# Attention batch I/O in halves, deferred weight stores, reordered output projection, and packed expert ids in the MoE stage

A Trainium2 kernel in raw Bass, reviewed for correctness before it was run.

## The reference

~~~python
import numpy as np
import jax
import jax.numpy as jnp
def _softmax(x, axis=-1):
    return jax.nn.softmax(x, axis=axis)
def _gelu(x):
    return jax.nn.gelu(x, approximate=True)
def _silu(x):
    return jax.nn.silu(x)
def _sigmoid(x):
    return jax.nn.sigmoid(x)
def _layernorm(x, axis=-1, eps=1e-05):
    m = jnp.mean(x, axis=axis, keepdims=True)
    v = jnp.var(x, axis=axis, keepdims=True)
    return (x - m) / jnp.sqrt(v + eps)
def _scatter_add(tgt, idx, src, axis=0):
    return tgt.at[idx].add(src)
def _segment_sum(src, seg, n):
    return jax.ops.segment_sum(src, seg, n)
kernel_name = 'mk_adaln_d1_jaxref_r8_dc4506'
def setup_inputs(seed: int=0):
    np.random.seed(seed)
    _w = jnp.asarray
    def _L0_attn_setup():
        import jax, jax.numpy as jnp
        import numpy as np
        HEADS = 16
        KV_HEADS = 4
        DIM_HEAD = 128
        DIM = 256
        ROPE_BASE = 10000.0
        def rotate_half(t):
            t1, t2 = jnp.split(t, 2, axis=-1)
            return jnp.concatenate((-t2, t1), axis=-1)
        def apply_rotary(t, cos, sin):
            return t * cos + rotate_half(t) * sin
        key = jax.random.key(seed)
        ks = jax.random.split(key, 6)
        b, n = (4, 128)
        s = 1.0 / np.sqrt(DIM)
        x = jax.random.normal(ks[0], (b, n, DIM), dtype=jnp.float32)
        Wq = jax.random.normal(ks[1], (DIM, HEADS * DIM_HEAD), dtype=jnp.float32) * s
        Wk = jax.random.normal(ks[2], (DIM, KV_HEADS * DIM_HEAD), dtype=jnp.float32) * s
        Wv = jax.random.normal(ks[3], (DIM, KV_HEADS * DIM_HEAD), dtype=jnp.float32) * s
        Wo = jax.random.normal(ks[4], (HEADS * DIM_HEAD, DIM), dtype=jnp.float32) * s
        head_scale = 1.0 + 0.02 * jax.random.normal(ks[5], (1, HEADS, 1, 1), dtype=jnp.float32)
        return {'x': x, 'Wq': Wq, 'Wk': Wk, 'Wv': Wv, 'Wo': Wo, 'head_scale': head_scale}
    _L0_attn_in = _L0_attn_setup()
    def _L0_ffn_setup():
        import jax, jax.numpy as jnp
        import numpy as np
        TOP_K = 4
        key = jax.random.key(seed)
        ks = jax.random.split(key, 5)
        H, I, E = (256, 96, 32)
        s = 0.02
        return {'hidden_states': jax.random.normal(ks[0], (1, 128, H), jnp.float32), 'router_w': jax.random.normal(ks[1], (E, H), jnp.float32) * s, 'gate_w': jax.random.normal(ks[2], (E, I, H), jnp.float32) * s, 'up_w': jax.random.normal(ks[3], (E, I, H), jnp.float32) * s, 'down_w': jax.random.normal(ks[4], (E, H, I), jnp.float32) * s}
    _L0_ffn_in = _L0_ffn_setup()
    _L0_c = _w((lambda *s: np.random.randn(*s).astype(np.float32) * 0.05)(4, 256))
    _L0_wmod = _w((lambda *s: np.random.randn(*s).astype(np.float32) * 0.05)(256, 6 * 256) * 256 ** (-0.5))
    _d = {'L0_attn_x': _L0_attn_in['x'], 'L0_attn_Wq': _L0_attn_in['Wq'], 'L0_attn_Wk': _L0_attn_in['Wk'], 'L0_attn_Wv': _L0_attn_in['Wv'], 'L0_attn_Wo': _L0_attn_in['Wo'], 'L0_attn_head_scale': _L0_attn_in['head_scale'], 'L0_ffn_router_w': _L0_ffn_in['router_w'], 'L0_ffn_gate_w': _L0_ffn_in['gate_w'], 'L0_ffn_up_w': _L0_ffn_in['up_w'], 'L0_ffn_down_w': _L0_ffn_in['down_w'], 'L0_c': _L0_c, 'L0_wmod': _L0_wmod}
    _x0 = _d['L0_attn_x']
    _d['L0_attn_x'] = jax.random.normal(jax.random.fold_in(jax.random.key(seed), 1), (4, 1024, 256), dtype=_x0.dtype)
    del _x0
    return _d
def reference(L0_attn_x, L0_attn_Wq, L0_attn_Wk, L0_attn_Wv, L0_attn_Wo, L0_attn_head_scale, L0_ffn_router_w, L0_ffn_gate_w, L0_ffn_up_w, L0_ffn_down_w, L0_c, L0_wmod):
    def _L0_attn_ref(x, Wq, Wk, Wv, Wo, head_scale):
        import jax, jax.numpy as jnp
        import numpy as np
        HEADS = 16
        KV_HEADS = 4
        DIM_HEAD = 128
        DIM = 256
        ROPE_BASE = 10000.0
        def rotate_half(t):
            t1, t2 = jnp.split(t, 2, axis=-1)
            return jnp.concatenate((-t2, t1), axis=-1)
        def apply_rotary(t, cos, sin):
            return t * cos + rotate_half(t) * sin
        b, n, _ = x.shape
        q = (x @ Wq).reshape(b, n, HEADS, DIM_HEAD).transpose(0, 2, 1, 3)
        k = (x @ Wk).reshape(b, n, KV_HEADS, DIM_HEAD).transpose(0, 2, 1, 3)
        v = (x @ Wv).reshape(b, n, KV_HEADS, DIM_HEAD).transpose(0, 2, 1, 3)
        inv_freq = 1.0 / ROPE_BASE ** (jnp.arange(0, DIM_HEAD, 2, dtype=jnp.float32) / DIM_HEAD)
        freqs = jnp.arange(n, dtype=jnp.float32)[:, None] * inv_freq[None, :]
        emb = jnp.concatenate((freqs, freqs), axis=-1)
        cos, sin = (jnp.cos(emb), jnp.sin(emb))
        q = apply_rotary(q, cos, sin)
        k = apply_rotary(k, cos, sin)
        rep = HEADS // KV_HEADS
        k = jnp.repeat(k, rep, axis=1)
        v = jnp.repeat(v, rep, axis=1)
        scale = 1.0 / jnp.sqrt(jnp.array(DIM_HEAD, dtype=x.dtype))
        scores = jnp.einsum('bhid,bhjd->bhij', q, k) * scale
        causal = jnp.tril(jnp.ones((n, n), dtype=bool))
        scores = jnp.where(causal, scores, jnp.finfo(scores.dtype).min)
        attn = jax.nn.softmax(scores, axis=-1)
        out = jnp.einsum('bhij,bhjd->bhid', attn, v)
        out = out * head_scale
        out = out.transpose(0, 2, 1, 3).reshape(b, n, HEADS * DIM_HEAD)
        return out @ Wo
    def _L0_ffn_ref(hidden_states, router_w, gate_w, up_w, down_w):
        import jax, jax.numpy as jnp
        import numpy as np
        TOP_K = 4
        B, S, H = hidden_states.shape
        E = router_w.shape[0]
        x = hidden_states.reshape(-1, H)
        logits = x @ router_w.T
        probs = jax.nn.softmax(logits.astype(jnp.float32), axis=-1)
        rw, sel = jax.lax.top_k(probs, TOP_K)
        rw = rw / jnp.sum(rw, axis=-1, keepdims=True)
        rw = rw.astype(x.dtype)
        def body(acc, expert):
            gw, uw, dw, e = expert
            w_tok = jnp.sum(jnp.where(sel == e, rw, 0.0), axis=-1)
            h = jax.nn.silu(x @ gw.T) * (x @ uw.T)
            y = h @ dw.T
            return (acc + w_tok[:, None] * y, None)
        acc0 = jnp.zeros_like(x)
        out, _ = jax.lax.scan(body, acc0, (gate_w, up_w, down_w, jnp.arange(E)))
        return out.reshape(B, S, H)
    x = L0_attn_x
    mod = (_silu(L0_c) @ L0_wmod).reshape(L0_c.shape[0], 6, 1, -1)
    sa, ca, ga, sb, cb, gb = (mod[:, 0], mod[:, 1], mod[:, 2], mod[:, 3], mod[:, 4], mod[:, 5])
    ga = (2 * (ga >= 0) - 1) * jnp.maximum(jnp.abs(ga), 0.25)
    gb = (2 * (gb >= 0) - 1) * jnp.maximum(jnp.abs(gb), 0.25)
    h = _layernorm(x, axis=-1) * (1 + ca) + sa
    x = x + ga * _L0_attn_ref(h, L0_attn_Wq, L0_attn_Wk, L0_attn_Wv, L0_attn_Wo, L0_attn_head_scale)
    h = _layernorm(x, axis=-1) * (1 + cb) + sb
    x = x + gb * _L0_ffn_ref(h, L0_ffn_router_w, L0_ffn_gate_w, L0_ffn_up_w, L0_ffn_down_w)
    return x
_drawn_inputs = setup_inputs
def setup_inputs(seed=0):
    import zlib
    import numpy as np
    out = dict(_drawn_inputs(seed))
    spreads = {}
    factors = {'L0_attn_head_scale': 8.0,
     'L0_ffn_router_w': 8.0,
     'L0_ffn_gate_w': 8.0,
     'L0_ffn_up_w': 8.0,
     'L0_ffn_down_w': 8.0}
    for name, (base, spread) in spreads.items():
        noise = np.random.default_rng([zlib.crc32(name.encode()), seed]).standard_normal(out[name].shape)
        drawn = base * np.exp(spread * noise) if base else spread * noise
        out[name] = jnp.asarray(drawn.astype(out[name].dtype))
    for name, factor in factors.items():
        out[name] = (out[name] * factor).astype(out[name].dtype)
    return out
~~~

## The kernel before

This version passed the check below.

Parts that the change does not touch are left out, as marked.

~~~python
from contextlib import ExitStack
import concourse.bass as bass
from concourse import mybir
ALU = mybir.AluOpType
ACT = mybir.ActivationFunctionType
AX_X = mybir.AxisListType.X
F32 = mybir.dt.float32
F32R = mybir.dt.float32r
BF16 = mybir.dt.bfloat16
U32 = mybir.dt.uint32
P = 128
B, N, D = 4, 1024, 256
H, KV, DH = 16, 4, 128
G = H // KV
T = N // P
KD = D // P
CH = 4
CW = CH * P
NTILE = KV * T
UNITS = KV * (T // CH)
WQ = (G + 2) * DH
WG = KD * WQ + G * D
KCOL, VCOL = G * DH, (G + 1) * DH
EPS = 1e-5
ONE = 1
PROJ = ["K", "V", "Q0", "Q1", "Q2", "Q3"]
def projected_in(n):
    if n // CH + 1 >= UNITS or n % CH == CH - 1:
        return []
    return PROJ[2 * (n % CH):2 * (n % CH) + 2]
def scores_at(n, j):
    nj = n % T + 1
    return [h for h in range(G) if h * max(nj - 1, 1) // G == j] if n + 1 < NTILE else []
def tile_order(n):
    nj, proj, unit, order = n % T + 1, projected_in(n), n // CH + 1, []
    before = projected_in(n - 1) if n else []
    if n:
        order.append(("split out", n - 1))
    for j in range(nj):
        order.append(("turn", j))
        if j == 0 and before and (n - 1) % T + 1 < 3:
            order.append(("rotate", before[0], (n - 1) // CH + 1))
        if j == min(1, nj - 1) and before:
            order.append(("rotate", before[1], (n - 1) // CH + 1))
        order += [("scores", h) for h in scores_at(n, j)]
        if j == 0 and proj:
            order.append(("project", proj[0], unit))
        if n and j == min(1, nj - 1):
            order.append(("out", n - 1, 0))
        if n and j == min(2, nj - 1):
            order.append(("out", n - 1, 1))
        if j == nj - 1 and nj >= 3 and proj:
            order.append(("rotate", proj[0], unit))
        if j:
            order.append(("values", j - 1))
    if proj:
        order.append(("project", proj[1], unit))
    return order + [("values", nj - 1)]
LAST_OUT = [("out", NTILE - 1, 0), ("out", NTILE - 1, 1)]
NRING = 3
def ring_fills():
    fills = [("norm", t) for t in range(T)] + [("project", p, 0) for p in PROJ]
    for n in range(NTILE):
        for step in tile_order(n):
            if step[0] == "turn":
                fills.append(("turn", n, step[1]))
            elif step[0] in ("project", "out"):
                fills.append(step)
    return fills + LAST_OUT
FILLS = ring_fills()
FILL = {what: k for k, what in enumerate(FILLS)}
NROT = UNITS * (G + 1)
NPROJ = UNITS * len(PROJ)
NPT = T + KV * T * (T + 1) // 2
NPV = NPT - T
NS = NTILE * G
# ... lines 77 to 83 left out
def attention(nc, x, wq, wk, wv, wo, hscale, c, wmod, cos, sin, ident, causal, rows_dram, modp, wsplit, x1, ident_sb):
    with ExitStack() as ctx:
        def sb(name, shape, dt=F32):
            return ctx.enter_context(nc.sbuf_tensor(name, shape, dt))
        def sem(name):
            return ctx.enter_context(nc.semaphore(name))
# ... lines 90 to 120 left out
        s_ps = ctx.enter_context(nc.psum_tensor("s_ps", [P, 2, N], F32))
        ring = ctx.enter_context(nc.psum_tensor("ring", [P, NRING, 512], F32))
        o_ps = ctx.enter_context(nc.psum_tensor("o_ps", [P, 512], F32))
        f32 = lambda ap: ap.bitcast(F32)
        wsplit_stored = [sem("wsplit_stored0"), sem("wsplit_stored1")]
        prepare(nc, ctx, sb, sem, wq, wk, wv, wo, hscale, c, wmod, cos, sin, ident, causal, wsplit,
                probs, wbuf, cos_sb, sin_sb, causal_sb, identb_sb, hs_sb, mhalf, eps, ident_sb, ga, rows_dram, modp,
                xacc, raw, swapped, rot, ysum, s_ps, ring, o_ps, wsplit_stored)
        w_loaded = [sem("w_loaded0"), sem("w_loaded1")]
        x_loaded = sem("x_loaded")
        x1_stored = sem("x1_stored")
        stats_done = sem("stats_done")
        mean_done = sem("mean_done")
        var_eps = sem("var_eps")
        rstd_done = sem("rstd_done")
        z_done = sem("z_done")
        pt_filled = sem("pt_filled")
        pt_emptied = sem("pt_emptied")
        pthi_done = sem("pthi_done")
        hhi_done = sem("hhi_done")
# ... lines 141 to 161 left out
        gate_go = sem("gate_go")
        gated = sem("gated")
        acc_done = sem("acc_done")
        def wqkv(par, half, k, col, width):
            return wbuf[:, par, half, k * WQ + col:k * WQ + col + width]
        def wo_part(par, half, h):
            return wbuf[:, par, half, KD * WQ + h * D:KD * WQ + (h + 1) * D]
        def bank(*what):
            return ring[:, FILL[what] % NRING]
        def rot_dest(p, unit, half):
            kv, c = divmod(unit, T // CH)
            if p == "K":
                return kbuf[:, kv % 2, half, c * CW:(c + 1) * CW]
            return qbuf[:, unit % 2, half, int(p[1]), :]
        block = ctx.enter_context(nc.Block())
        @block.sync
        def _(sp):
            sp.sem_inc(x1_stored, ONE)
            for g in range(2):
                sp.sem_inc(w_loaded[g], 16)
            with sp.Fori(0, B) as b:
                sp.wait_ge(x1_stored, ONE + b * 16)
                sp.dma_start(xacc[:], x[bass.ds(b, 1), :, :].rearrange("o (t p) d -> p (o t) d", p=P)).then_inc(x_loaded, 16)
                def swap(p, unit):
                    r = rot_index(p, unit)
                    sp.wait_ge(raw_done, ONE + b * NROT + r + 1)
                    sp.dma_start(swapped[0:64, r % 2, :], raw[64:128, r % 2, :]).then_inc(swap_done[r % 2], 16)
                    sp.dma_start(swapped[64:128, r % 2, :], raw[0:64, r % 2, :]).then_inc(swap_done[r % 2], 16)
                def reload(kv):
                    sp.wait_ge(out_filled, b * 2 * NTILE + 2 * (kv + 1) * T)
                    sp.wait_ge(wsplit_stored[kv % 2], 32)
                    sp.dma_start(wbuf[:, kv % 2].rearrange("p s w -> p (s w)").bitcast(F32),
                                 wsplit[(kv + 2) % KV]).then_inc(w_loaded[kv % 2], 16)
                for p in PROJ:
                    if p != "V":
                        swap(p, 0)
                for n in range(NTILE):
                    for p in projected_in(n):
                        if p != "V":
                            swap(p, n // CH + 1)
                    if n and n % T == 0:
                        reload(n // T - 1)
                reload(KV - 1)
                sp.wait_ge(acc_done, ONE + b * T + T)
                sp.dma_start(x1[bass.ds(b, 1), :, :].rearrange("o (t p) d -> p (o t) d", p=P), xacc[:]).then_inc(x1_stored, 16)
            sp.wait_ge(x1_stored, ONE + 16 * B)
            for g in range(2):
                sp.wait_ge(w_loaded[g], 16 * (1 + 2 * B))
        @block.tensor
        def _(pe):
            for started in (pv_done, pt_filled):
                pe.sem_inc(started, ONE)
            def three(out, a, w, start, stop):
                pe.matmul(out, a(0), w(0), start=start, stop=False)
                pe.matmul(out, a(0), w(1), start=False, stop=False)
                return pe.matmul(out, a(1), w(0), start=False, stop=stop)
            with pe.Fori(0, B) as b:
# ... lines 219 to 233 left out
                def project(p, unit):
# ... lines 235 to 237 left out
                    pe.wait_ge(w_loaded[kv % 2], b * 32 + 16 * (kv // 2 + 1))
                    pe.wait_ge(hlo_done, ONE + b * T + CH * (c + 1))
                    if p == "V":
                        for t in range(CH):
# ... lines 242 to 272 left out
                def values(n, j):
                    a, kv = pt_index(n, j), n // T
                    if j == 0:
                        pe.wait_ge(olo_done, ONE + b * NTILE + n)
                        pe.wait_ge(vlo_done, b * UNITS + n // CH + 1)
                    pe.wait_ge(pt_emptied, ONE + b * NPT + a + 1)
                    three(o_ps[:, :], lambda f: vbuf[:, kv % 2, f, j, :], lambda f: pt[:, a % 2, f, :],
# ... lines 280 to 386 left out
        def _(dve):
            for started in (pt_emptied, linv_done, olo_done, rot_done, sum_done):
                dve.sem_inc(started, ONE)
            with dve.Fori(0, B) as b:
                def rot_cos(p, unit):
# ... lines 392 to 402 left out
                    dve.tensor_tensor(rot[:, r % 2, :], raw[:, r % 2, :], cos_sb[:, c * CW:(c + 1) * CW],
                                      ALU.mult).then_inc(cos_done, 1)
                def rot_sum(p, unit):
                    if p == "V":
# ... lines 407 to 410 left out
                    dve.tensor_tensor(rot[:, r % 2, :], rot[:, r % 2, :], swapped[:, r % 2, :],
                                      ALU.add).then_inc(rot_done, 1)
                def row_max(n, h):
                    s, w = n * G + h, (n % T + 1) * P
                    dve.wait_ge(scores_done, b * NS + s + 1)
                    dve.tensor_reduce(negmax[:, s % 4:s % 4 + 1], s_ps[:, s % 2, 0:w], AX_X, ALU.max,
                                      negate=True).then_inc(max_done, 1)
                def turned_low(n, j):
                    a = pt_index(n, j)
# ... lines 420 to 428 left out
                def sum_out(n, half):
                    dve.wait_ge(out_filled, b * 2 * NTILE + 2 * n + half + 1)
                    dve.wait_ge(rrow_done, b * NTILE + n + 1)
                    for q in range(G // 2):
                        h, y = half * (G // 2) + q, bank("out", n, half)[:, q * D:(q + 1) * D]
                        t, r = ysum[:, n % T, :], rrow[:, n % 2, half * (G // 2) + q:half * (G // 2) + q + 1]
                        if n < T and h == 0:
                            dve.wait_ge(acc_done, ONE + b * T)
                            dve.tensor_scalar(t, y, r, None, ALU.mult).then_inc(sum_done, 1)
                        else:
                            dve.wait_ge(sum_done, ONE + b * NTILE * G + n * G + h)
                            dve.scalar_tensor_tensor(out=t, in0=y, scalar=r, in1=t, op0=ALU.mult, op1=ALU.add).then_inc(sum_done, 1)
                dve.wait_ge(x_loaded, b * 16 + 16)
                for t in range(T):
                    dve.bn_stats(stats[:, t, :], xacc[:, t, :]).then_inc(stats_done, 1)
                dve.wait_ge(stats_done, b * T + T)
                dve.memset(mark[:], 0.0)
                for t in range(T):
                    dve.bn_aggr(mv[:, t, :], stats[:, t, :]).then_inc(mean_done, 1)
                dve.wait_ge(rstd_done, b + 1)
                def shift(t):
                    dve.wait_ge(pt_filled, ONE + b * NPT + t + 1)
                    dve.wait_ge(hlo_done, ONE + b * T + max(t - 1, 0))
                    for k in range(KD):
# ... lines 453 to 456 left out
                for t in range(T):
                    dve.wait_ge(pt_filled, ONE + b * NPT + max(t - 1, 0))
                    dve.tensor_scalar(z[:, t % 2, :], xacc[:, t, :], mv[:, t, 0:1], rstd[:, 1, t:t + 1],
                                      ALU.subtract, ALU.mult).then_inc(z_done, 1)
                    if t:
                        shift(t - 1)
# ... lines 463 to 490 left out
        def _(pool):
            for started in (acc_done, hlo_done, rotlo_done):
                pool.sem_inc(started, ONE)
            with pool.Fori(0, B) as b:
                def rot_sin(p, unit):
# ... lines 496 to 500 left out
                    pool.tensor_tensor(swapped[:, r % 2, :], swapped[:, r % 2, :], sin_sb[:, c * CW:(c + 1) * CW],
                                       ALU.mult).then_inc(sin_done, 1)
                def rot_low(p, unit):
                    if p == "V":
# ... lines 505 to 509 left out
                def scale_rows(n):
# ... lines 511 to 513 left out
                    pool.tensor_tensor(rrow[:, n % 2, :], linv[:, n % 2, :], hs_sb[:, kv * G:(kv + 1) * G],
                                       ALU.mult).then_inc(rrow_done, 1)
                def add_out(n):
                    t = n % T
                    pool.wait_ge(sum_done, ONE + b * NTILE * G + (n + 1) * G)
                    pool.sem_inc(gate_go, 1)
                    pool.tensor_tensor(ysum[:, t, :], ysum[:, t, :], ga[:, bass.ds(b, 1), :].rearrange("p o d -> p (o d)"),
                                       ALU.mult).then_inc(gated, 1)
                    pool.wait_ge(gated, b * T + t + 1)
                    pool.tensor_tensor(xacc[:, t, :], xacc[:, t, :], ysum[:, t, :], ALU.add).then_inc(acc_done, 1)
                pool.wait_ge(x_loaded, b * 16 + 16)
                pool.wait_ge(mean_done, b * T + T)
                pool.tensor_tensor(rstd[:, 0, :], mv[:, :, 1], eps[:], ALU.add).then_inc(var_eps, 1)
                pool.wait_ge(var_eps, b + 1)
                pool.tensor_tensor(rstd[:, 1, :], rstd[:, 0, :], mhalf[:], ALU.pow).then_inc(rstd_done, 1)
                for t in range(T):
                    pool.wait_ge(hhi_done, b * T + t + 1)
                    pool.tensor_tensor(ht[:, 1, :, t * P:(t + 1) * P], hf[:, t % 2], f32(ht[:, 0, :, t * P:(t + 1) * P]),
                                       ALU.subtract).then_inc(hlo_done, 1)
                for q, p in enumerate(PROJ):
# ... lines 534 to 547 left out
def prepare(nc, ctx, sb, sem, wq, wk, wv, wo, hscale, c, wmod, cos, sin, ident, causal, wsplit,
# ... lines 549 to 577 left out
    with block_cm as block:
        @block.sync
        def _(sp):
# ... lines 581 to 589 left out
            def load_group(n):
# ... lines 591 to 594 left out
                for k in range(KD):
                    dst = wraw[g][:, k * WQ:(k + 1) * WQ]
                    rows = slice(k * P, (k + 1) * P)
                    sp.dma_start(dst[:, 0:KCOL], wq[rows, kv * KCOL:(kv + 1) * KCOL]).then_inc(wraw_loaded[g], 16)
                    sp.dma_start(dst[:, KCOL:VCOL], wk[rows, kv * DH:(kv + 1) * DH]).then_inc(wraw_loaded[g], 16)
                    sp.dma_start(dst[:, VCOL:WQ], wv[rows, kv * DH:(kv + 1) * DH]).then_inc(wraw_loaded[g], 16)
                sp.dma_start(wraw[g][:, KD * WQ:].rearrange("p (h n) -> p h n", h=G),
                             wo[kv * G * DH:(kv + 1) * G * DH, :].rearrange("(h p) n -> p h n", p=P)).then_inc(wraw_loaded[g], 16)
            def store_group(n):
                sp.wait_ge(wlo_done, n + 1)
                sp.dma_start(wsplit[order[n]], wbuf[:, order[n] % 2].rearrange("p s w -> p (s w)").bitcast(F32)).then_inc(wsplit_stored[order[n] % 2], 16)
            load_group(0)
            load_group(1)
            store_group(0)
            load_group(2)
            store_group(1)
            load_group(3)
            store_group(2)
            store_group(3)
            sp.wait_ge(gate_steps, 10 + 2 * B)
            for k, row in enumerate((gb, shift_row, scale_row)):
                sp.dma_start(rows_dram[k:k + 1], row[0:1]).then_inc(const_loaded, 16)
            sp.wait_ge(const_loaded, 16 * 8)
        @block.scalar
        def _(act):
            act.wait_ge(mod_loaded, 16 * (KD * B + 1))
            act.activation(c_act[:, 0], c_sb[:], ACT.Exp, scale=-1.0).then_inc(exp_done, 1)
            for n, kv in enumerate(order):
                act.wait_ge(wraw_loaded[kv % 2], 16 * (3 * KD + 1) * (n // 2 + 1))
                if n >= 2:
                    act.wait_ge(wsplit_stored[kv % 2], 16)
                act.copy(wbuf[:, kv % 2, 0, :], wraw[kv % 2]).then_inc(whi_done, 1)
        @block.vector
        def _(dve):
            dve.memset(mhalf[:], -0.5)
            dve.memset(eps[:], EPS).then_inc(mhalf_set, 1)
            dve.wait_ge(exp_done, 1)
            dve.tensor_scalar(c_act[:, 1], c_act[:, 0], 1.0, None, ALU.add).then_inc(silu_steps, 1)
            dve.wait_ge(silu_steps, 1)
            dve.reciprocal(c_act[:, 2], c_act[:, 1]).then_inc(silu_steps, 1)
            dve.wait_ge(silu_steps, 2)
            dve.tensor_tensor(c_act[:, 0], c_act[:, 2], c_sb[:], ALU.mult).then_inc(silu_steps, 1)
            dve.wait_ge(silu_steps, 3)
            for k in range(KD):
# ... lines 639 to 655 left out
            for half, dest in enumerate((ga, gb)):
                src = s_ps[:, half, :]
                dve.wait_ge(gate_filled, half + 1)
                dve.tensor_scalar(signs[0], src, 0.0, 2.0, ALU.is_ge, ALU.mult).then_inc(gate_steps, 1)
                dve.wait_ge(gate_steps, steps + 1)
                dve.tensor_scalar(signs[2], signs[0], -1.0, None, ALU.add).then_inc(gate_steps, 1)
                dve.wait_ge(gate_steps, steps + 2)
                dve.tensor_tensor(signs[1], src, signs[2], ALU.mult).then_inc(gate_steps, 1)
                dve.wait_ge(gate_steps, steps + 3)
                dve.scalar_tensor_tensor(out=dest[:].rearrange("p b d -> p (b d)") if half == 0 else swapped[:].rearrange("p s w -> p (s w)"),
                                         in0=signs[1], scalar=0.25, in1=signs[2],
                                         op0=ALU.max, op1=ALU.mult).then_inc(gate_steps, 1)
                dve.wait_ge(gate_steps, steps + 4)
                steps += 4
            split_low(2)
            dve.wait_ge(mhalf_set, 2)
            for bb in range(B):
                dve.wait_ge(gate_filled, 3 + bb)
                dve.tensor_copy(shift_row[:, bb, :], rows_ps[bb][:, 0:D]).then_inc(gate_steps, 1)
                dve.tensor_scalar(scale_row[:, bb, :], rows_ps[bb][:, D:2 * D], 1.0, None, ALU.add).then_inc(gate_steps, 1)
            split_low(3)
        @block.gpsimd
# ... lines 678 to 699 left out
                last.then_inc(gate_filled, 1)
            pe.wait_ge(gate_steps, 1)
            for bb in range(B):
                for k in range(KD):
                    last = pe.matmul(rows_ps[bb][:, :], c_wide[:, k, bb, :], wm[:, k, 3 * D:5 * D], start=(k == 0), stop=(k == KD - 1))
                last.then_inc(gate_filled, 1)
E, TOPK, FI = 32, 4, 96
NTOK = B * N
NSLOT_TILES = NTOK * TOPK // P + E
FU = 8
STORE_LAG = FU - 1
def route(nc, x1, rows_dram, rw, gw, uw, dw, idtab, h2, ydram, out, tri, iota_e, ebase, iota_m, tokens, ident_sb):
    with ExitStack() as ctx:
        def sb(name, shape, dt=F32):
            return ctx.enter_context(nc.sbuf_tensor(name, shape, dt))
        def sem(name):
            return ctx.enter_context(nc.semaphore(name))
        def bank(name, dt=F32):
            return ctx.enter_context(nc.psum_tensor(name, [P, 512], dt))
        banks = [bank(f"bank{i}") for i in range(8)]
        wgu = sb("wgu", [P, KD, E, 2 * FI])
        wd = sb("wd", [P, E, D])
        x_all = sb("x_all", [P, B * T, D])
        w4_all = sb("w4_all", [P, B * T + FU, TOPK])
        hot_all = sb("hot_all", [P, B * T, TOPK, E], BF16)
        rank_all = sb("rank_all", [P, B * T, E])
        totals = sb("totals", [P, E])
        etab = sb("etab", [P, NSLOT_TILES], mybir.dt.int32)
        offtab = sb("offtab", [P, NSLOT_TILES], mybir.dt.int32)
        pos_all = sb("pos_all", [P, B * T + FU, TOPK], U32)
        route_tokens(nc, banks, gw, uw, dw, wgu, wd, x1, x_all, rows_dram, rw, idtab, h2, tri, iota_e, ebase, tokens, ident_sb,
                     w4_all, hot_all, rank_all, totals, iota_m, etab, offtab, pos_all)
        experts(nc, banks, idtab, h2, ydram, wgu, wd, etab, offtab, ident_sb)
        combine(nc, x_all, rows_dram, ydram, out, w4_all, pos_all)
def route_tokens(nc, banks, gw, uw, dw, wgu, wd, x1, x_all, rows_dram, rw, idtab, h2, tri, iota_e, ebase, tokens, ident_sb,
                 w4_all, hot_all, rank_all, totals, iota_m, etab, offtab, pos_all):
    EG = 2
    WFILLS = EG + EG // 2
    with ExitStack() as ctx:
        sb = lambda name, shape, dt=F32: ctx.enter_context(nc.sbuf_tensor(name, shape, dt))
        sem = lambda name: ctx.enter_context(nc.semaphore(name))
# ... lines 741 to 775 left out
        M = NSLOT_TILES
# ... lines 777 to 779 left out
        ones_e = sb("ones_e", [P, E])
        upto = sb("upto", [P, E])
        base = sb("base", [P, 2, E])
        place = sb("place", [P, B * T, E])
        places = sb("places", [P, B * T, TOPK, E])
        zero = places[:].rearrange("p t j e -> p (t j e)")[:, 0:NTOK * E // P]
        pos_f = sb("pos_f", [P, B * T, TOPK])
        passed = work[:].rearrange("p k n -> p (k n)")[:, 0:M * E].rearrange("p (m e) -> p m e", e=E)
        tile_e = sb("tile_e", [P, 3, M])
        off_f = sb("off_f", [P, 4, M])
        iota_m_sb = sb("iota_m_sb", [P, M])
        step_done = sem("placing_step_done")
        x_loaded = [sem(f"x_loaded2_{b}") for b in range(B)]
        graw = sb("graw", [P, 2, 2, EG, D])
        draw = sb("draw", [P, 2, EG, KD, FI])
        raw_loaded = [sem("raw_loaded0"), sem("raw_loaded1")]
        turned = sem("turned")
        weight_copied = sem("weight_copied")
        names = """const2 zeroed tab_set mod_loaded2 h2_stored rw_turned rwt_done stats2 mean2 var2 rstd2_done norm2 scaled2
# ... lines 799 to 804 left out
        def _(sp):
# ... lines 806 to 811 left out
            for b in range(B):
                sp.dma_start(x_all[:, b * T:(b + 1) * T], x1[b:b + 1].rearrange("o (t p) d -> p (o t) d", p=P)).then_inc(x_loaded[b], 16)
            sp.wait_ge(s["zeroed"], 1)
            sp.dma_start(idtab.rearrange("(p n) o -> p (n o)", p=P), zero.bitcast(U32)).then_inc(s["tab_set"], 16)
# ... lines 816 to 823 left out
            with sp.Fori(0, B) as b:
                sp.wait_ge(s["h2_stored"], ONE + b * 16)
                for k in range(2):
                    sp.dma_start(mod[:, k, :], rows_dram[k + 1:k + 2, bass.ds(b, 1), :].rearrange("a b d -> a (b d)").broadcast_to([P, D])).then_inc(s["mod_loaded2"], 16)
                sp.wait_ge(s["h2_done"], b + 1)
                sp.dma_start(h2[bass.ds(b, 1), :, :].rearrange("o (t p) d -> p (o t) d", p=P), hb).then_inc(s["h2_stored"], 16)
            for g in range(2, E // EG):
                sp.wait_ge(turned, WFILLS * (g - 1))
# ... lines 832 to 835 left out
        def _(dve):
# ... lines 837 to 845 left out
            for t in range(B * T):
                if t % T == 0:
                    dve.wait_ge(x_loaded[t // T], 16)
                dve.bn_stats(st[:, t, :], x_all[:, t, :]).then_inc(s["stats2"], 1)
            for t in range(B * T):
# ... lines 851 to 854 left out
            with dve.Fori(0, B) as b:
# ... lines 856 to 889 left out
                dve.wait_ge(s["mask_done"], b + 1)
                dve.tensor_reduce(batch_sum[:], mask[:].rearrange("p t e -> p e t"), AX_X, ALU.add).then_inc(s["bsum_done"], 1)
                dve.wait_ge(s["e4_done"], b + 1)
                dve.tensor_reduce(esum[:, 0, :], e4[:], AX_X, ALU.add).then_inc(s["esum_done"], 1)
                dve.wait_ge(s["esum_done"], b + 1)
                dve.reciprocal(esum[:, 1, :], esum[:, 0, :]).then_inc(s["einv_done"], 1)
                dve.wait_ge(s["einv_done"], b + 1)
                dve.tensor_tensor(w4_all[:, tiles], e4[:], esum[:, 1, :].rearrange("p (t o) -> p t o", o=1).broadcast_to([P, T, TOPK]),
                                  ALU.mult).then_inc(s["w4_done"], 1)
                dve.wait_ge(s["rank_filled"], b + 1)
                dve.tensor_copy(rank[:].rearrange("p t e -> p (t e)"), banks[5][:, 0:T * E]).then_inc(s["rank_copied"], 1)
                dve.wait_ge(s["rank_copied"], b + 1)
                dve.tensor_copy(rank_all[:, tiles].rearrange("p t e -> p (t e)"), rank[:].rearrange("p t e -> p (t e)")).then_inc(s["rankall_done"], 1)
                dve.tensor_tensor(slot[:], rank[:], ebase_sb[:].rearrange("p (o e) -> p o e", o=1).broadcast_to([P, T, E]),
                                  ALU.add).then_inc(s["slot_done"], 1)
                dve.wait_ge(s["slot_done"], b + 1)
                for j in range(TOPK):
                    last = dve.tensor_tensor(slots[:, :, j, :], hot[:, :, j, :], slot[:], ALU.mult)
                last.then_inc(s["slots_done"], 1)
                dve.wait_ge(s["slots_done"], b + 1)
                dve.tensor_reduce(slot_f[:], slots[:], AX_X, ALU.add).then_inc(s["slotf_done"], 1)
                dve.wait_ge(s["slotf_done"], b + 1)
                dve.wait_ge(s["slots_free"], ONE + b)
                dve.tensor_copy(slot_u[:], slot_f[:]).then_inc(s["slotu_done"], 1)
                dve.tensor_tensor(runsum[:], runsum[:], batch_sum[:], ALU.add).then_inc(s["runsum_done"], 1)
            dve.wait_ge(s["totals_filled"], 1)
            dve.tensor_copy(totals[:], banks[7][:, 0:E]).then_inc(s["totals_filled"], 1)
# ... lines 917 to 938 left out
            step(dve.tensor_reduce(pos_f[:], places[:], AX_X, ALU.add))
            step(dve.tensor_copy(pos_all[:, 0:B * T], pos_f[:]))
            step(dve.memset(pos_all[:, B * T:], 0))
            step(dve.memset(w4_all[:, B * T:], 0.0))
            step(dve.tensor_tensor(passed, wide(upto[:], M), iota_m_sb[:].rearrange("p (m o) -> p m o", o=1).broadcast_to([P, M, E]), ALU.is_le))
            step(dve.tensor_reduce(tile_e[:, 0], passed, AX_X, ALU.add))
            step(dve.tensor_tensor(passed, passed, wide(ntiles[:], M), ALU.mult))
            step(dve.tensor_reduce(off_f[:, 0], passed, AX_X, ALU.add))
            step(dve.tensor_scalar(tile_e[:, 1], tile_e[:, 0], float(E - 1), None, ALU.min))
            step(dve.tensor_copy(etab[:], tile_e[:, 1]))
            step(dve.tensor_tensor(off_f[:, 1], iota_m_sb[:], off_f[:, 0], ALU.subtract))
            step(dve.tensor_scalar(off_f[:, 2], off_f[:, 1], float(P), None, ALU.mult))
            step(dve.scalar_tensor_tensor(out=off_f[:, 3], in0=tile_e[:, 1], scalar=float(NTOK), in1=off_f[:, 2], op0=ALU.mult, op1=ALU.add))
            step(dve.tensor_scalar(tile_e[:, 2], off_f[:, 3], float(NTOK * E - P), None, ALU.min))
            step(dve.tensor_copy(offtab[:], tile_e[:, 2]))
        @block.scalar
        def _(act):
            with act.Fori(0, B) as b:
                for q in range(T // 2):
# ... lines 958 to 971 left out
        def _(pe):
# ... lines 973 to 1000 left out
            pe.wait_ge(s["runsum_done"], B + ONE)
            pe.matmul(banks[7][:, 0:E], ones[:], runsum[:], start=True, stop=True).then_inc(s["totals_filled"], 1)
            pe.wait_ge(s["logits_copied"], B)
            pe.wait_ge(s["rank_copied"], B)
# ... lines 1005 to 1041 left out
def experts(nc, banks, idtab, h2, ydram, wgu, wd, etab, offtab, ident_sb):
    with ExitStack() as ctx:
        sb = lambda name, shape, dt=F32: ctx.enter_context(nc.sbuf_tensor(name, shape, dt))
        sem = lambda name: ctx.enter_context(nc.semaphore(name))
# ... lines 1046 to 1066 left out
        M = NSLOT_TILES
# ... lines 1068 to 1082 left out
        def _(sp):
            def step(m, u, edge):
                if not edge or m < M:
                    off = sp.value_load(offtab[0:1, bass.ds(m, 1)], min_val=0, max_val=NTOK * E - P)
                    if not edge or m >= FU:
                        sp.wait_ge(gathered[u], (m - FU - u) * (16 // FU) + 16)
                        sp.sem_inc(sp_go, 1)
                    sp.dma_start(ids[u][:], idtab[bass.ds(off, P), :]).then_inc(id_loaded[u], 16)
                if not edge or m >= STORE_LAG:
                    q, v = m - STORE_LAG, (u - STORE_LAG) % FU
                    sp.wait_ge(y_copied, q + 1)
                    sp.sem_inc(sp_go, 1)
                    sp.dma_start(ydram[bass.ds(q * P, P), :], y[:, v, :]).then_inc(y_stored[v], 16)
            stepped(sp, step, STORE_LAG)
            for u in range(FU):
                sp.wait_ge(y_stored[u], 16 * (M // FU))
        @block.gpsimd
        def _(pool):
            def step(m, u, edge):
                pool.wait_ge(id_loaded[u], (m - u) * (16 // FU) + 16)
                if not edge or m >= FU:
                    pool.wait_ge(x_turned, m - FU + 1)
                pool.sem_inc(gather_go, 1)
                pool.indirect_dma_start(xg[u][:], None, h2_rows, bass.IndirectOffsetOnAxis(ap=ids[u][:], axis=0)).then_inc(gathered[u], 16)
            stepped(pool, step)
        @block.tensor
        def _(pe):
            expert_of = {}
            def step(m, u, edge):
                if not edge or m < M:
                    pe.wait_ge(gathered[u], (m - u) * (16 // FU) + 16)
                    if not edge or m >= 2:
                        pe.wait_ge(x_copied, m - 1)
                    for k in range(KD):
                        last = pe.transpose(x_ps[u % 2][:, k * P:(k + 1) * P], xg[u][:, k * P:(k + 1) * P], ident_sb[:])
                    last.then_inc(x_turned, 1)
                if not edge or 1 <= m < M + 1:
                    q, v = m - 1, (u - 1) % FU
                    e = pe.value_load(etab[0:1, bass.ds(q, 1)], min_val=0, max_val=E - 1)
                    if edge or u < FU - 2:
                        expert_of[q if edge else u + 2] = e
                    pe.wait_ge(x_copied, q + 1)
                    if not edge or q >= 2:
                        pe.wait_ge(prod_done, q - 1)
                    for k in range(KD):
                        last = pe.matmul(gu_ps[v % 2][:, 0:2 * FI], xt[:, v, k, :], wgu[:, k, bass.ds(e, 1), :].rearrange("p o c -> p (o c)"),
                                         start=(k == 0), stop=(k == KD - 1))
                    last.then_inc(gu_done, 1)
                if not edge or 2 <= m < M + 2:
                    q, v = m - 2, (u - 2) % FU
                    pe.wait_ge(prod_done, q + 1)
                    if not edge or q >= 2:
                        pe.wait_ge(p_copied, q - 1)
                    pe.transpose(p_ps[v % 2][0:FI, 0:P], act_out[:, v, :], ident_sb[:]).then_inc(p_turned, 1)
                if not edge or 3 <= m < M + 3:
                    q, v = m - 3, (u - 3) % FU
                    if (q if edge else u) in expert_of and (edge or u >= 2) and m < M if edge else u >= 2:
                        e = expert_of[q if edge else u]
                    else:
                        e = pe.value_load(etab[0:1, bass.ds(q, 1)], min_val=0, max_val=E - 1)
                    pe.wait_ge(p_copied, q + 1)
                    if not edge or q >= 2:
                        pe.wait_ge(y_copied, q - 1)
                    pe.matmul(y_ps[v % 2][:, 0:D], at[0:FI, v, :], wd[0:FI, bass.ds(e, 1), :].rearrange("p o c -> p (o c)"),
                              start=True, stop=True).then_inc(y_done, 1)
            stepped(pe, step, 3)
        @block.scalar
        def _(act):
            def step(m, u, edge):
                if not edge or m < M:
                    act.wait_ge(x_turned, m + 1)
# ... lines 1154 to 1160 left out
                if not edge or 2 <= m < M + 2:
                    q, v = m - 2, (u - 2) % FU
                    act.wait_ge(p_turned, q + 1)
                    if not edge or q >= FU:
                        act.wait_ge(y_done, q - FU + 1)
                    act.copy(at[0:FI, v, :], p_ps[v % 2][0:FI, 0:P]).then_inc(p_copied, 1)
            stepped(act, step, 2)
        @block.vector
        def _(dve):
            def step(m, u, edge):
                if not edge or 1 <= m < M + 1:
                    q, v = m - 1, (u - 1) % FU
                    dve.wait_ge(silu_done, q + 1)
                    if not edge or q >= FU:
                        dve.wait_ge(p_turned, q - FU + 1)
                    dve.tensor_tensor(act_out[:, v, :], gu_ps[v % 2][:, FI:2 * FI], sig[:, v, :], ALU.mult).then_inc(prod_done, 1)
                if not edge or 3 <= m < M + 3:
                    q, v = m - 3, (u - 3) % FU
# ... lines 1179 to 1183 left out
def combine(nc, x_all, rows_dram, ydram, out, w4_all, pos_all):
    with ExitStack() as ctx:
        sb = lambda name, shape, dt=F32: ctx.enter_context(nc.sbuf_tensor(name, shape, dt))
        sem = lambda name: ctx.enter_context(nc.semaphore(name))
        CU = 4
# ... lines 1189 to 1203 left out
        def _(sp):
            sp.dma_start(gb[:].rearrange("p b d -> p (b d)"), rows_dram[0:1].rearrange("a b d -> a (b d)").broadcast_to([P, B * D])).then_inc(gb_loaded, 16)
            with sp.Fori(0, B) as b:
                for i in range(0, T, CU):
                    sp.wait_ge(added, b * T + i + CU)
                    sp.dma_start(out[bass.ds(b, 1), i * P:(i + CU) * P, :].rearrange("o (t p) d -> p (o t) d", p=P),
                                 x_all[:, bass.ds(b * T + i, CU), :]).then_inc(stored, 16)
            sp.wait_ge(stored, 16 * B * T // CU)
        @block.gpsimd
# ... lines 1213 to 1246 left out
def build(nc, x, wq, wk, wv, wo, hscale, rw, gw, uw, dw, c, wmod, cos, sin, ident, causal, tri, iota_e, ebase, iota_m, tokens, out):
    dram = lambda name, shape, dt=F32: nc.dram_tensor(name, shape, dt).ap()
# ... lines 1249 to 1254 left out
    with ExitStack() as ctx:
        modp = ctx.enter_context(nc.sbuf_tensor("modp", [P, 6, KD, B], F32))
        ident_sb = ctx.enter_context(nc.sbuf_tensor("ident_sb", [P, P], F32))
        attention(nc, x, wq, wk, wv, wo, hscale, c, wmod, cos, sin, ident, causal, rows, modp, wsplit, x1, ident_sb)
        route(nc, x1, rows, rw, gw, uw, dw, idtab, h2, ydram, out, tri, iota_e, ebase, iota_m, tokens, ident_sb)
_INS = ['L0_attn_x', 'L0_attn_Wq', 'L0_attn_Wk', 'L0_attn_Wv', 'L0_attn_Wo', 'L0_attn_head_scale', 'L0_ffn_router_w',
# ... lines 1261 to 1276 left out
def kernel(**inputs):
# ... lines 1278 to 1285 left out
    for name, a in given.items():
        arrays[f"in_{name}_dram"] = a
        args.append(nc.dram_tensor(f"in_{name}_dram", a.shape, _mybir.dt.from_np(a.dtype), kind="ExternalInput").ap())
    args.append(nc.dram_tensor("out_0_dram", (B, N, D), _mybir.dt.float32, kind="ExternalOutput").ap())
# ... lines 1290 to 1293 left out
~~~

## The change

The change shortens waits at batch edges. `xacc` is loaded and stored in two halves with a semaphore pair each, and the last two split-weight stores move out of `prepare` so that the first x load goes ahead of them. In tiles with no projection work, the second half of the previous tile's output projection moves to just before the last `values` step, giving PE work while the last turned tile is split. In the expert stage, four 5-bit expert ids are packed into one int32, so PE loads one word per four tiles and takes each id out by shift and mask.

~~~diff
--- before.py
+++ after.py
@@ -33,8 +33,9 @@
     return [h for h in range(G) if h * max(nj - 1, 1) // G == j] if n + 1 < NTILE else []
 def tile_order(n):
     nj, proj, unit, order = n % T + 1, projected_in(n), n // CH + 1, []
     before = projected_in(n - 1) if n else []
+    late = n > 0 and not proj
     if n:
         order.append(("split out", n - 1))
     for j in range(nj):
         order.append(("turn", j))
@@ -46,16 +47,18 @@
         if j == 0 and proj:
             order.append(("project", proj[0], unit))
         if n and j == min(1, nj - 1):
             order.append(("out", n - 1, 0))
-        if n and j == min(2, nj - 1):
+        if n and j == min(2, nj - 1) and not late:
             order.append(("out", n - 1, 1))
         if j == nj - 1 and nj >= 3 and proj:
             order.append(("rotate", proj[0], unit))
         if j:
             order.append(("values", j - 1))
     if proj:
         order.append(("project", proj[1], unit))
+    if late:
+        order.append(("out", n - 1, 1))
     return order + [("values", nj - 1)]
 LAST_OUT = [("out", NTILE - 1, 0), ("out", NTILE - 1, 1)]
 NRING = 3
 def ring_fills():
@@ -126,10 +129,10 @@
         prepare(nc, ctx, sb, sem, wq, wk, wv, wo, hscale, c, wmod, cos, sin, ident, causal, wsplit,
                 probs, wbuf, cos_sb, sin_sb, causal_sb, identb_sb, hs_sb, mhalf, eps, ident_sb, ga, rows_dram, modp,
                 xacc, raw, swapped, rot, ysum, s_ps, ring, o_ps, wsplit_stored)
         w_loaded = [sem("w_loaded0"), sem("w_loaded1")]
-        x_loaded = sem("x_loaded")
-        x1_stored = sem("x1_stored")
+        x_loaded = [sem("x_loaded0"), sem("x_loaded1")]
+        x1_stored = [sem("x1_stored0"), sem("x1_stored1")]
         stats_done = sem("stats_done")
         mean_done = sem("mean_done")
         var_eps = sem("var_eps")
         rstd_done = sem("rstd_done")
@@ -167,22 +170,29 @@
         def wo_part(par, half, h):
             return wbuf[:, par, half, KD * WQ + h * D:KD * WQ + (h + 1) * D]
         def bank(*what):
             return ring[:, FILL[what] % NRING]
+        def tiles_of(rows, b, g):
+            return rows[bass.ds(b, 1), g * CW:(g + 1) * CW, :].rearrange("o (t p) d -> p (o t) d", p=P)
         def rot_dest(p, unit, half):
             kv, c = divmod(unit, T // CH)
             if p == "K":
                 return kbuf[:, kv % 2, half, c * CW:(c + 1) * CW]
             return qbuf[:, unit % 2, half, int(p[1]), :]
         block = ctx.enter_context(nc.Block())
         @block.sync
         def _(sp):
-            sp.sem_inc(x1_stored, ONE)
+            for g in range(2):
+                sp.sem_inc(x1_stored[g], ONE)
             for g in range(2):
                 sp.sem_inc(w_loaded[g], 16)
-            with sp.Fori(0, B) as b:
-                sp.wait_ge(x1_stored, ONE + b * 16)
-                sp.dma_start(xacc[:], x[bass.ds(b, 1), :, :].rearrange("o (t p) d -> p (o t) d", p=P)).then_inc(x_loaded, 16)
+            def batch(b, first):
+                for g in range(2):
+                    sp.wait_ge(x1_stored[g], ONE + b * 16)
+                    sp.dma_start(xacc[:, g * CH:(g + 1) * CH], tiles_of(x, b, g)).then_inc(x_loaded[g], 16)
+                if first:
+                    for g in range(2):
+                        sp.dma_start(wsplit[g], wbuf[:, g].rearrange("p s w -> p (s w)").bitcast(F32)).then_inc(wsplit_stored[g], 16)
                 def swap(p, unit):
                     r = rot_index(p, unit)
                     sp.wait_ge(raw_done, ONE + b * NROT + r + 1)
                     sp.dma_start(swapped[0:64, r % 2, :], raw[64:128, r % 2, :]).then_inc(swap_done[r % 2], 16)
@@ -200,12 +210,17 @@
                         if p != "V":
                             swap(p, n // CH + 1)
                     if n and n % T == 0:
                         reload(n // T - 1)
+                for g in range(2):
+                    sp.wait_ge(acc_done, ONE + b * T + (g + 1) * CH)
+                    sp.dma_start(tiles_of(x1, b, g), xacc[:, g * CH:(g + 1) * CH]).then_inc(x1_stored[g], 16)
                 reload(KV - 1)
-                sp.wait_ge(acc_done, ONE + b * T + T)
-                sp.dma_start(x1[bass.ds(b, 1), :, :].rearrange("o (t p) d -> p (o t) d", p=P), xacc[:]).then_inc(x1_stored, 16)
-            sp.wait_ge(x1_stored, ONE + 16 * B)
+            batch(0, True)
+            with sp.Fori(1, B) as b:
+                batch(b, False)
+            for g in range(2):
+                sp.wait_ge(x1_stored[g], ONE + 16 * B)
             for g in range(2):
                 sp.wait_ge(w_loaded[g], 16 * (1 + 2 * B))
         @block.tensor
         def _(pe):
@@ -437,10 +452,11 @@
                             dve.tensor_scalar(t, y, r, None, ALU.mult).then_inc(sum_done, 1)
                         else:
                             dve.wait_ge(sum_done, ONE + b * NTILE * G + n * G + h)
                             dve.scalar_tensor_tensor(out=t, in0=y, scalar=r, in1=t, op0=ALU.mult, op1=ALU.add).then_inc(sum_done, 1)
-                dve.wait_ge(x_loaded, b * 16 + 16)
                 for t in range(T):
+                    if t % CH == 0:
+                        dve.wait_ge(x_loaded[t // CH], b * 16 + 16)
                     dve.bn_stats(stats[:, t, :], xacc[:, t, :]).then_inc(stats_done, 1)
                 dve.wait_ge(stats_done, b * T + T)
                 dve.memset(mark[:], 0.0)
                 for t in range(T):
@@ -520,9 +536,8 @@
                     pool.tensor_tensor(ysum[:, t, :], ysum[:, t, :], ga[:, bass.ds(b, 1), :].rearrange("p o d -> p (o d)"),
                                        ALU.mult).then_inc(gated, 1)
                     pool.wait_ge(gated, b * T + t + 1)
                     pool.tensor_tensor(xacc[:, t, :], xacc[:, t, :], ysum[:, t, :], ALU.add).then_inc(acc_done, 1)
-                pool.wait_ge(x_loaded, b * 16 + 16)
                 pool.wait_ge(mean_done, b * T + T)
                 pool.tensor_tensor(rstd[:, 0, :], mv[:, :, 1], eps[:], ALU.add).then_inc(var_eps, 1)
                 pool.wait_ge(var_eps, b + 1)
                 pool.tensor_tensor(rstd[:, 1, :], rstd[:, 0, :], mhalf[:], ALU.pow).then_inc(rstd_done, 1)
@@ -608,10 +623,8 @@
             store_group(0)
             load_group(2)
             store_group(1)
             load_group(3)
-            store_group(2)
-            store_group(3)
             sp.wait_ge(gate_steps, 10 + 2 * B)
             for k, row in enumerate((gb, shift_row, scale_row)):
                 sp.dma_start(rows_dram[k:k + 1], row[0:1]).then_inc(const_loaded, 16)
             sp.wait_ge(const_loaded, 16 * 8)
@@ -705,8 +718,9 @@
                 last.then_inc(gate_filled, 1)
 E, TOPK, FI = 32, 4, 96
 NTOK = B * N
 NSLOT_TILES = NTOK * TOPK // P + E
+PACK, EBITS = 4, 5
 FU = 8
 STORE_LAG = FU - 1
 def route(nc, x1, rows_dram, rw, gw, uw, dw, idtab, h2, ydram, out, tri, iota_e, ebase, iota_m, tokens, ident_sb):
     with ExitStack() as ctx:
@@ -723,9 +737,9 @@
         w4_all = sb("w4_all", [P, B * T + FU, TOPK])
         hot_all = sb("hot_all", [P, B * T, TOPK, E], BF16)
         rank_all = sb("rank_all", [P, B * T, E])
         totals = sb("totals", [P, E])
-        etab = sb("etab", [P, NSLOT_TILES], mybir.dt.int32)
+        etab = sb("etab", [P, NSLOT_TILES // PACK], mybir.dt.int32)
         offtab = sb("offtab", [P, NSLOT_TILES], mybir.dt.int32)
         pos_all = sb("pos_all", [P, B * T + FU, TOPK], U32)
         route_tokens(nc, banks, gw, uw, dw, wgu, wd, x1, x_all, rows_dram, rw, idtab, h2, tri, iota_e, ebase, tokens, ident_sb,
                      w4_all, hot_all, rank_all, totals, iota_m, etab, offtab, pos_all)
@@ -785,8 +799,9 @@
         zero = places[:].rearrange("p t j e -> p (t j e)")[:, 0:NTOK * E // P]
         pos_f = sb("pos_f", [P, B * T, TOPK])
         passed = work[:].rearrange("p k n -> p (k n)")[:, 0:M * E].rearrange("p (m e) -> p m e", e=E)
         tile_e = sb("tile_e", [P, 3, M])
+        packed = sb("packed", [P, PACK - 1, M // PACK])
         off_f = sb("off_f", [P, 4, M])
         iota_m_sb = sb("iota_m_sb", [P, M])
         step_done = sem("placing_step_done")
         x_loaded = [sem(f"x_loaded2_{b}") for b in range(B)]
@@ -944,9 +959,13 @@
             step(dve.tensor_reduce(tile_e[:, 0], passed, AX_X, ALU.add))
             step(dve.tensor_tensor(passed, passed, wide(ntiles[:], M), ALU.mult))
             step(dve.tensor_reduce(off_f[:, 0], passed, AX_X, ALU.add))
             step(dve.tensor_scalar(tile_e[:, 1], tile_e[:, 0], float(E - 1), None, ALU.min))
-            step(dve.tensor_copy(etab[:], tile_e[:, 1]))
+            e_of = lambda k: tile_e[:, 1].rearrange("p (w k) -> p w k", k=PACK)[:, :, k]
+            for k in range(PACK - 1):
+                high = e_of(PACK - 1) if k == 0 else packed[:, k - 1]
+                step(dve.scalar_tensor_tensor(out=packed[:, k], in0=high, scalar=float(1 << EBITS), in1=e_of(PACK - 2 - k), op0=ALU.mult, op1=ALU.add))
+            step(dve.tensor_copy(etab[:], packed[:, PACK - 2]))
             step(dve.tensor_tensor(off_f[:, 1], iota_m_sb[:], off_f[:, 0], ALU.subtract))
             step(dve.tensor_scalar(off_f[:, 2], off_f[:, 1], float(P), None, ALU.mult))
             step(dve.scalar_tensor_tensor(out=off_f[:, 3], in0=tile_e[:, 1], scalar=float(NTOK), in1=off_f[:, 2], op0=ALU.mult, op1=ALU.add))
             step(dve.tensor_scalar(tile_e[:, 2], off_f[:, 3], float(NTOK * E - P), None, ALU.min))
@@ -1106,10 +1125,18 @@
                 pool.indirect_dma_start(xg[u][:], None, h2_rows, bass.IndirectOffsetOnAxis(ap=ids[u][:], axis=0)).then_inc(gathered[u], 16)
             stepped(pool, step)
         @block.tensor
         def _(pe):
-            expert_of = {}
+            words = {}
+            def expert(m, u, back, edge):
+                word, k = divmod((m if edge else u) - back, PACK)
+                if (edge, word) not in words:
+                    at = word if edge else (m - u) // PACK + word
+                    words[edge, word] = pe.value_load(etab[0:1, bass.ds(at, 1)], min_val=0, max_val=(1 << EBITS * PACK) - 1)
+                return (words[edge, word] >> EBITS * k) & (E - 1)
             def step(m, u, edge):
+                if (m if edge else u) == 0:
+                    words.clear()
                 if not edge or m < M:
                     pe.wait_ge(gathered[u], (m - u) * (16 // FU) + 16)
                     if not edge or m >= 2:
                         pe.wait_ge(x_copied, m - 1)
@@ -1117,11 +1144,9 @@
                         last = pe.transpose(x_ps[u % 2][:, k * P:(k + 1) * P], xg[u][:, k * P:(k + 1) * P], ident_sb[:])
                     last.then_inc(x_turned, 1)
                 if not edge or 1 <= m < M + 1:
                     q, v = m - 1, (u - 1) % FU
-                    e = pe.value_load(etab[0:1, bass.ds(q, 1)], min_val=0, max_val=E - 1)
-                    if edge or u < FU - 2:
-                        expert_of[q if edge else u + 2] = e
+                    e = expert(m, u, 1, edge)
                     pe.wait_ge(x_copied, q + 1)
                     if not edge or q >= 2:
                         pe.wait_ge(prod_done, q - 1)
                     for k in range(KD):
@@ -1135,12 +1160,9 @@
                         pe.wait_ge(p_copied, q - 1)
                     pe.transpose(p_ps[v % 2][0:FI, 0:P], act_out[:, v, :], ident_sb[:]).then_inc(p_turned, 1)
                 if not edge or 3 <= m < M + 3:
                     q, v = m - 3, (u - 3) % FU
-                    if (q if edge else u) in expert_of and (edge or u >= 2) and m < M if edge else u >= 2:
-                        e = expert_of[q if edge else u]
-                    else:
-                        e = pe.value_load(etab[0:1, bass.ds(q, 1)], min_val=0, max_val=E - 1)
+                    e = expert(m, u, 3, edge)
                     pe.wait_ge(p_copied, q + 1)
                     if not edge or q >= 2:
                         pe.wait_ge(y_copied, q - 1)
                     pe.matmul(y_ps[v % 2][:, 0:D], at[0:FI, v, :], wd[0:FI, bass.ds(e, 1), :].rearrange("p o c -> p (o c)"),
~~~

## The check

The check is the build for the chip, then a run in the instruction-level simulator with its race detector on. The run must end, and the outputs must be finite and agree with the reference within bounds. The ways it can end:

A. it passes
B. a data race: two accesses to the same memory (SBUF, PSUM or DRAM) that nothing orders, a PSUM bank conflict among them
C. a semaphore race: a wait that different increments can meet, or an increment or clear that is not ordered with a wait and can change what the wait sees
D. deadlock or hang: instructions wait on each other for ever, whether the build finds the cycle, the simulator stops, or the run times out
E. NaN or inf turns up in an output or on the way
F. wrong values: finite, but they differ from the reference by more than the check allows
G. a read of memory that was never written or still holds another tile's data, or an access out of bounds
H. the build refuses the kernel: no space, an operand or instruction that the hardware rules do not allow, or a check of the builder such as low-precision accumulation
I. the chip stops the program with an error

## The review, before the run

**Deferred weight stores (least trusted, with the register expressions below).** `store_group(2)` and `store_group(3)` waited on `wlo_done`. The new `sp.dma_start(wsplit[g], wbuf[:, g]...)` does not. In `prepare`, DVE runs `split_low(3)` after the last `gate_steps` increment, so SP can finish its part while `wbuf[:, 1]` is still being written. The end of `prepare`'s block must therefore order the two. The file already relies on that: `experts` reads `etab` and `offtab`, written in an earlier block, with no semaphore. The x load over possibly shared scratch rests on the same barrier.
- Contents: `w_loaded` starts at 16 and `reload(0)` fetches `wsplit[2]`, so `wbuf` ends `prepare` holding groups 0 and 1. The new stores match.
- Counts: `wsplit_stored[g]` gets 16 in `prepare` and 16 here. `reload` waits for 32 before overwriting `wbuf[:, kv % 2]`, so the store has finished reading. PE only reads meanwhile.

**Halved x traffic.**
- `x1_stored[g]` is 1, then 1 + 16(b+1). The load waits `ONE + b * 16`, and the final wait is 1 + 64.
- Store g waits `acc_done` ≥ 1 + 8b + 4(g+1). `add_out` increments once per t in order, so exactly those tiles are done. Pool writes the other half meanwhile, which is disjoint.
- `x_loaded[g]` reaches 16(b+1). DVE waits at t = 0 and t = 4. No later load can overshoot, because it depends on this batch's `acc_done`.
- Pool lost its `x_loaded` wait, but `mean_done` ≥ 8b+8 follows all `bn_stats`, which follow both loads. The order is transitive.
- `reload(KV - 1)` now follows the `acc_done` waits. Nothing in the current batch needs it, and all swaps have been issued, so no cycle forms.
- `batch(0, True)` plus `Fori(1, B)` covers four batches. Integer `bass.ds` is already used in edge steps.

**Reordered output projection.** `late` holds for n%4 == 3 and n = 28..31, so nj ≥ 4.
- `FILL` is rebuilt from `tile_order`, so bank numbers follow. Each output half still appears once and in `out_filled` order.
- For nj = 4 the fills are turn0, turn1, out0, turn2, turn3, out1. out1 reuses out0's bank, whose DVE drain needs nothing later on PE.
- out(n-1,1) still precedes `values(n, nj-1)`, so the next output split cannot overwrite its operands.
- Fills total 8+6+144+42+64 = 264, divisible by 3, so banks align across batches. The last three are now all outputs. The next batch's first norm fill follows `z_done`, which follows x1 storage, `acc_done` and every `sum_done`.
- The engine loops are partly unseen. A hard-coded order there would be the deadlock risk.

**Packed ids.** M = 160 gives 40 words. The three steps form e3·32+e2, then ·32+e1, then ·32+e0. The maximum is 2^20−1, exact under the 2^24 limit for fp32 compute in the Trainium skill's page "VectorE: DVE Perf Modes". Each operation is a `step`, so the dependent operations keep their order. `packed` takes 480 bytes per partition, which the smaller `etab` frees.

**PE word cache.**
- In the loop m−u is a multiple of 8. At u=0, back=1, divmod(−1,4) = (−1,3), which is tile m−1. Back=3 gives (−1,1), which is tile m−3.
- Words −1, 0 and 1 are loaded at u = 0, 1 and 5. These loads stand in the loop's body, so each trip makes them afresh.
- The epilogue uses the `True` key. Word 39 has no entry under it yet, so it is loaded afresh.
- The address range is 3..39 in the loop, within 40.
- `//`, `>>` and `&` on runtime values are new here. `bass.ds(e, 1)` needs a bound of 31, which the mask gives if the builder tracks it.

Chances: A 82%, B 4%, C 1%, D 5%, E 0.5%, F 2%, G 1%, H 4%, I 0.5%.
Forecast: A

## The result

The version passed the check.

## Why

The run decides the outcome: it ended, the race detector reported nothing, and the values matched. What follows is why the code supports that. No variant with a part removed is shown, so every slip named below is not run.

**Deferred weight stores.** The new `sp.dma_start(wsplit[g], wbuf[:, g]...)` has no `wlo_done` wait, although `split_low(3)` comes after DVE's last `gate_steps` increment. The end of `prepare`'s block has to order the two. No printed text states that a block's end is a barrier, but a clean race-detector run fits it.

Each `wsplit_stored[g]` receives 16 in `prepare` and 16 in the first batch. `sp.wait_ge(wsplit_stored[kv % 2], 32)` is the full total, so the store has read `wbuf` before `reload` overwrites it. A wait for 16 would already have been met by the 16 from `prepare`.

**Halved x traffic.** Each half has its own load and store semaphore, and every wait is for a full count. The Trainium skill's page "DMA: Bandwidth & Descriptors" says two DMAs in flight on one semaphore can satisfy a partial count early. One shared `x_loaded` with a first wait of 16 would have been open to that.

Store g waits for `ONE + b * T + (g + 1) * CH`, which is every tile up to the end of its half. Both stores are issued only after the swaps, and each load of the next batch waits for the store of its own half. Pool's dropped `x_loaded` wait is covered: `mean_done` follows all `bn_stats`, and those follow both loads.

**Late output half.** `late` holds for n % 4 == 3 and for n = 28 to 31, so nj is at least 4. `FILL` is built from `tile_order`, so the bank numbers move with it. Fills per batch are 8 + 6 + 144 + 42 + 64 = 264, or 88 turns of three banks. The late item stands before `("values", nj - 1)`. Had it followed that step, the next split of `o_ps` would no longer have been ordered after its operand reads by PE's order alone.

Reload timing survives too. `reload(0)` waits for `out_filled` of 16, which needs `("out", 7, 1)`. Tile 8 has projections, so that item is not late.

**Packed ids.** The top field is e_of(3) and the lowest is e_of(0), and `>> EBITS * k` undoes that order. The largest word is 2^20 − 1. That is under the 2^24 limit for exact integers in fp32 compute that the review cited. Five ids per word would need 25 bits and could lose the low ones.

The source is `tile_e[:, 1]`, already clamped to 31. `tile_e[:, 0]` counts up to 32 experts, so an unclamped 32 would carry into the neighbouring field.

**Word cache.** In the loop, words −1, 0 and 1 are loaded at u = 0, 1 and 5. That is three loads a trip, where the old code made ten. Floor `divmod` sends u = 0 with back 3 to (−1, 1), which is tile m − 3. In the epilogue, tiles 157 to 159 all fall in word 39, loaded afresh under an `edge` key.

**Not settled.** The engine loops that walk `tile_order`, the ring's wait lines, the definition of `order`, and `stepped` are left out. For those places only the pass speaks.

## On a chip

The pass is a simulator run. It does not show how `>>` and `&` on a loaded word behave on a chip's PE sequencer, nor any speed gain; no chip run or timing is shown. The Trainium skill's PSUM page says that two engines on one bank and quadrant at the same time raise an error on the chip, and the reordered ring relies on wait lines left out above to avoid that.

## The review in hindsight

The forecast was right. The deciding steps were the transitive order for Pool ("`mean_done` ≥ 8b+8 follows all `bn_stats`"), the full-count check on `wsplit_stored`, and the divmod trace of the word cache at u = 0.

There is one real gap. The late `("out", n - 1, 1)` also delays the `sum_out(n - 1, 1)` that reads `rrow[:, (n - 1) % 2, ...]`. `scale_rows(n + 1)`, two tiles on, writes the same slot. The review followed the bank and the split operands but never listed `rrow`. No printed line orders the two, so any wait that does lies in left-out lines, and the review could have marked it as a place to check but not closed it. The race detector found no fault there.

The review also leaned on `experts` reading `etab` without a visible semaphore as proof that blocks end in a barrier. That was a fair inference from printed code, though some lines between the two blocks are left out.

## What to carry to other kernels

When a step is moved later in a shared schedule, list every buffer its consumers read, small double-buffered scales included, and check each against its next writer. When small integers are packed through fp32 arithmetic, check that the largest packed word stays below 2^24 and that each field is clamped before packing.
